# A change to a kernel

A Trainium2 kernel in raw Bass. Each change is traced through the code before it is run; then its result is given, and at the end why.

## The inputs

The reference program's inputs, by name, type and shape:

~~~text
L0_attn_resid: float32 [4, 512, 512]
L0_attn_Wq: float32 [512, 512]
L0_attn_Wk: float32 [512, 128]
L0_attn_Wv: float32 [512, 128]
L0_attn_Wo: float32 [512, 512]
L0_ffn_W_gate: float32 [1376, 512]
L0_ffn_W_up: float32 [1376, 512]
L0_ffn_W_down: float32 [512, 1376]
~~~

## The kernel

This version passes the check below. Parts that the changes do not touch are left out, as marked.

~~~python
from contextlib import ExitStack
import concourse.bass as bass
from concourse import mybir
F32 = mybir.dt.float32
F32R = mybir.dt.float32r
BF16 = mybir.dt.bfloat16
AXIS = mybir.AxisListType
ALU = mybir.AluOpType
ACT = mybir.ActivationFunctionType
P = 128
B, T, D = 4, 512, 512
NKV, GROUP, DH = 8, 4, 16
F = 1376
TT, KC = T // P, D // P
QT = D // P
KVW = NKV * DH
FT = -(-F // P)
FW = [min(P, F - P * f) for f in range(FT)]
FIRST = (D + 2 * KVW) // (2 * P)
SCALE = float(DH) ** -0.5
EPS = 1e-5
MASKED = -1.0e30
CHUNK_N = [T - P * c for c in range(TT)]
CHUNK_AT = [sum(CHUNK_N[:c]) for c in range(TT + 1)]
HEADS_OF = [min(2, T // n) for n in CHUNK_N]
BANK_AT = [sum(GROUP // h for h in HEADS_OF[:i]) for i in range(TT + 1)]
# ... lines 27 to 40 stand in the diff
SUMS_SLOT, INVERSE_SLOT = 7, 12
WO_HI, WO_LO, O_LOAD, CTX_SCALE, CTX_HI, CTX_LO = 2, 4, 2, 5, 6, 7
LAST_SLOT = {9: ("W", 0), 13: ("W", 1), 17: ("W", 2), 21: ("W", 3), 25: ("T", 0), 26: ("T", 1), 27: ("T", 2),
             28: ("T", 3)}
MEAN_AFTER, NORMAL_AFTER = 2, 3
FFN_LOAD, FFN_HI, FFN_LO = 14, 19, 25
ROTATE_AFTER, HI_AFTER, LO_AFTER = 1, 3, 4
# ... lines 48 to 60 left out
PRE_BANKS = 1 + S_BANKS
def positive(count):
    return not isinstance(count, int) or count > 0
def last_in_bank(k):
    if k >= S_BANKS:
        return k - S_BANKS
    return max(n for n in range(BANKS_OF) if n % S_BANKS == k) - BANKS_OF
class Handover:
    def __init__(self, nc, ctx):
        def sb(name, shape, dt=F32):
            return ctx.enter_context(nc.sbuf_tensor(name, shape, dt))
        def sem(name):
            return ctx.enter_context(nc.semaphore(name))
        self.wo = [sb(f"wo_{p}", [P, KC, D], F32R) for p in ("hi", "lo")]
        self.w = [sb(f"w_{p}", [P, KC, D + 2 * KVW], F32R) for p in ("hi", "lo")]
# ... lines 76 to 80 left out
        self.xt = [sb(f"xt_{p}", [P, KC, T], F32R) for p in ("hi", "lo")]
        self.ident = sb("ident", [P, P])
# ... lines 83 to 98 left out
def load_o(sp, d, to, b, t):
    o = d["o"][b].rearrange("g (j s w) t -> s (g j) w t", j=GROUP, s=2)[0]
    for c in range(KC):
        heads, at = slice(P // DH * c, P // DH * (c + 1)), slice(P * t, P * (t + 1))
        sp.dma_start(to.o_in[:, t % 2, c], o[heads, :, at]).then_inc(to.o_loaded[t % 2], DMA)
        sp.dma_start(to.inverse[:, t % 2, c], d["inverse"][b, heads, at].unsqueeze(1).broadcast_to(
# ... lines 105 to 133 left out
def row_sums(d, b):
    return d["o"][b].rearrange("g (j s w) (k t) -> s w (g j) k t", j=GROUP, s=2, k=TT)[1, 0]
def row_inverses(d, b):
    return d["inverse"][b].rearrange("h (k t) -> (h k) t", k=TT)
def phase_1(nc, d, to):
    with ExitStack() as ctx:
        def sb(name, shape, dt=F32):
            return ctx.enter_context(nc.sbuf_tensor(name, shape, dt))
        def psum(name, shape):
            return ctx.enter_context(nc.psum_tensor(name, shape, F32))
# ... lines 144 to 151 stand in the diff
        w_hi, w_lo = to.w
        x_in, xn, (xt_hi, xt_lo) = to.x, to.xn, to.xt
        stats = sb("stats", [P, TT, 6])
        mean_var = sb("mean_var", [P, TT, 2])
        var_eps = sb("var_eps", [P, TT])
        rstd = sb("rstd", [P, TT])
        carrier = sb("carrier", [P, 2, TT])
        rot_c = sb("rot_c", [P, 2, T])
        rot_s = sb("rot_s", [P, 2, T])
        r_hi = sb("r_hi", [P, 2, T], F32R)
        r_lo = sb("r_lo", [P, 2, T], F32R)
# ... lines 163 to 172 stand in the diff
        sums = sb("sums", [P, P])
        w_raw = probs[:].rearrange("p r j t -> p (r j t)")[:, 0:KC * (D + 2 * KVW)].rearrange("p (c n) -> p c n", c=KC)
        ps_s = psum("ps_s", [P, S_BANKS, T])
        ps_t = psum("ps_t", [P, S_BANKS, T])
        ps_o = psum("ps_o", [P, T])
        ps_d = psum("ps_d", [P, T])
        def dense_bank(unit):
            if isinstance(unit, int) and unit < PRE_DENSE and unit % PRE_BANKS:
                return ps_t[:, unit % PRE_BANKS - 1]
            return ps_d[:]
        consts_ready = sem("consts_ready")
        const_step = sem("const_step")
        rows_cleared = sem("rows_cleared")
# ... lines 186 to 205 left out
        rows_staged = [sem(f"rows_staged{r}") for r in range(RING)]
        scores_ready = sem("scores_ready")
# ... lines 208 to 210 left out
        m_staged = [sem(f"m_staged{r}") for r in range(2)]
        scores_t_ready = sem("scores_t_ready")
# ... lines 213 to 218 left out
        wo_split = sem("wo_split")
        ffn_loaded = sem("first_ffn_loaded")
        ffn_hi_ready = sem("first_ffn_hi_ready")
        sums_loaded = sem("sums_loaded")
        inverse_ready = sem("inverse_ready")
        inverse_stored = sem("inverse_stored")
        o_stored = [sem(f"o_stored{r}") for r in range(2)]
# ... lines 226 to 231 stand in the diff
            return o_sb[:, g % 2]
        def first_ctx(t):
            return [part[:, t % 2].rearrange("p (c t) -> p c t", c=QT) for part in (r_hi, r_lo)]
        def w_unit(t):
            return LAST_UNIT0 + LAST_NO[[s for s, u in LAST_SLOT.items() if u == ("W", t)][0]]
        block = ctx.enter_context(nc.Block())
        @block.sync
        def _(sp):
# ... lines 240 to 243 left out
            for at, name, width in ((D, "wk", KVW), (0, "wq", D), (D + KVW, "wv", KVW)):
                sp.dma_start(w_raw[:, :, at:at + width],
# ... lines 246 to 249 left out
            def copy_raw(n):
                name = ("wg", "wu", "wd")[n // 4]
                rows = d[name].shape[0] // 4
                at = slice(rows * (n % 4), rows * (n % 4 + 1))
                sp.dma_start(d[name + "_raw"][at], d[name][at]).then_inc(raw_copied, DMA)
            def store_rotated(b, k):
                sp.wait_ge(r_lo_ready, N_ROPE * b + k + 1)
                to = d["k_parts"][b] if k == 0 else d["q_parts"][b, P // DH * (k - 1):P // DH * k]
                for part, tile in enumerate((r_hi, r_lo, r_hi) if k == 0 else (r_hi, r_hi, r_lo)):
                    sp.dma_start(to[:, part], tile[:, k % 2, :].bitcast(F32)).then_inc(r_stored[k], DMA)
            def stage_rows(b, g, n):
                used = BANKS_OF * (n - RING + 1)
                if not isinstance(used, int):
                    sp.compute_val(used)
                if g == 0:
                    sp.wait_ge(r_stored[0], R_STORE * (b + 1))
                if g % 2 == 0:
                    sp.wait_ge(r_stored[1 + g // 2], R_STORE * (b + 1))
                if positive(used):
                    sp.wait_ge(scores_t_ready, used)
# ... lines 270 to 283 stand in the diff
                to_dram = d["o"][b, g] if g >= 0 else d["o"][b - 1, NKV - 1]
                sp.dma_start(to_dram, o_tile(b, g)).then_inc(to.last_o_stored if last else o_stored[g % 2], DMA)
            def load_sums(b):
                for stored in o_stored:
                    sp.wait_ge(stored, DMA * NKV // 2 * (b + 1))
                sp.dma_start(sums[:], row_sums(d, b)).then_inc(sums_loaded, DMA)
            def store_inverse(b):
                sp.wait_ge(inverse_ready, b + 1)
                sp.dma_start(row_inverses(d, b), sums[:]).then_inc(inverse_stored, DMA)
            def prepare_batch_0(slot):
# ... lines 294 to 299 left out
                if slot == FFN_LOAD:
                    sp.wait_ge(dense_ready, LAST_UNIT0)
                    for at, name in ((0, "wg_raw"), (FIRST * P, "wu_raw")):
                        sp.dma_start(w_lo[:, :, at:at + FIRST * P].bitcast(F32),
# ... lines 304 to 310 left out
                kind, t = LAST_SLOT.get(slot - 2, "--")
                if kind == "W" and t + 2 < TT:
                    sp.wait_ge(dense_evacuated, LAST_UNIT0 + LAST_NO[slot - 2] + 1)
                    load_residual(sp, d, to, 0, t + 2)
            def iteration(b, has_next):
# ... lines 316 to 318 left out
                unit0 = UNITS * b + PRE_UNITS
                number = UNIT_NO if has_next else LAST_NO
                for slot in range(TT * NKV):
                    g, i = slot // TT, slot % TT
                    if i == 0 and g + 3 < NKV:
                        stage_rows(b, g + 3, NKV * b + g + 3)
                    if i == 0 and g + 3 >= NKV and has_next:
# ... lines 326 to 332 stand in the diff
                    if not positive(b) and i >= 2 and g < 6:
                        copy_raw(2 * g + i - 2)
                    if positive(b) and slot == SUMS_SLOT:
                        load_sums(b - 1)
                    if positive(b) and slot == INVERSE_SLOT + 1:
                        store_inverse(b - 1)
                    if not has_next:
# ... lines 340 to 342 left out
            sp.wait_ge(rows_cleared, 2 * RING)
# ... lines 344 to 356 left out
            for r, stored in enumerate(o_stored):
# ... lines 358 to 360 left out
            sp.wait_ge(inverse_stored, DMA * (B - 1))
        @block.gpsimd
        def _(pool):
            pool.memset(half[:], -0.5)
            pool.memset(eps[:], EPS)
            pool.memset(v_ones[:], 1.0)
            pool.memset(ident[:], 0.0)
# ... lines 368 to 378 stand in the diff
                nc.gpsimd.tensor_tensor(var_eps[:], mean_var[:, :, 1], eps[:], ALU.add).then_inc(var_ready, 1)
                pool.wait_ge(var_ready, b + 1)
                nc.gpsimd.tensor_tensor(rstd[:], var_eps[:], half[:], ALU.pow).then_inc(rstd_ready, 1)
            def rotate(b, k, unit):
                r = k % 2
                pool.wait_ge(dense_evacuated, unit + 1)
                nc.gpsimd.tensor_tensor(rot_s[:, r], rot_s[:, r], sin[:], ALU.mult).then_inc(rope_sin, 1)
# ... lines 386 to 393 stand in the diff
            def mask_probs(b, g, c):
                n = NKV * b + g
                pool.wait_ge(exp_done, BANKS_OF * n + BANK_AT[c + 1])
                nc.gpsimd.tensor_tensor(carrier[:, g % 2, c:c + 1], half[:, 0:1], half[:, 0:1], ALU.add)
                diagonal = probs[:, g % 2, :, CHUNK_AT[c]:CHUNK_AT[c] + P]
                nc.gpsimd.affine_select(out=diagonal, in_=diagonal, compare_op=ALU.is_ge, fill=0.0, base=0,
                                        pattern=[[0, GROUP], [1, P]], channel_multiplier=-1).then_inc(probs_masked, 1)
            def iteration(b, has_next):
                for slot in range(TT * NKV):
                    if has_next and slot == MEAN_SLOT:
                        layernorm_scale(b + 1)
                    kind, t = LAST_SLOT.get(slot - MEAN_AFTER, "--")
                    if not has_next and kind == "W":
                        tile_rstd(pool, to, t)
                    kind, k = UNIT_SLOT.get(slot - ROTATE_AFTER, "--")
                    if has_next and kind == "R":
# ... lines 410 to 415 left out
        def _(act):
# ... lines 417 to 431 left out
                act.wait_ge(dense_ready, unit + 1)
                act.wait_ge(dense_evacuated, unit)
                nc.scalar.copy(v_next[:].rearrange("p t n -> p (t n)"), dense_bank(unit)).then_inc(dense_evacuated, 1)
            def v_place(b, unit):
                act.wait_ge(dense_evacuated, unit + 1)
                nc.scalar.copy(v_ones[:, :, :, 0:DH].rearrange("p t h w -> p (t h) w"),
                               v_next[:].rearrange("p t (h w) -> p (t h) w", w=DH)).then_inc(v_ready, 1)
# ... lines 439 to 445 stand in the diff
                for u in range(GROUP // heads):
                    n = BANKS_OF * (NKV * b + g) + BANK_AT[c] + u
                    if c == 0 and u == 0:
                        if positive(NKV * b + g - 1):
# ... lines 450 to 456 stand in the diff
                act.wait_ge(pv_done, NKV * b + g + 1)
                if positive(NKV // 2 * b + g // 2):
                    act.wait_ge(o_stored[g % 2], DMA * (NKV // 2 * b + g // 2))
                nc.scalar.copy(o_tile(b, g), ps_o[:]).then_inc(o_evacuated, 1)
            def first_ctx_high(t):
                if t < 2:
                    act.wait_ge(r_stored[N_ROPE - 1 - t], R_STORE * B)
# ... lines 464 to 466 left out
            def iteration(b, has_next):
                unit0 = UNITS * b + PRE_UNITS
                slots, number = (UNIT_SLOT, UNIT_NO) if has_next else (LAST_SLOT, LAST_NO)
                for slot in range(TT * NKV):
                    g, i = slot // TT, slot % TT
                    kind, k = slots.get(slot - 1, "--")
                    if kind == "T":
                        xt_high(unit0 + number[slot - 1], k)
                    if kind == "V":
                        v_features(unit0 + number[slot - 1])
                    if kind == "U":
# ... lines 478 to 484 stand in the diff
                    exponentials(b, g, i)
                    kind, k = slots.get(slot - HI_AFTER, "--")
                    if kind == "R":
                        rotated_high(b + 1, k)
                    if not has_next and (slot - CTX_HI) % TT == 0 and 0 <= slot - CTX_HI < TT * TT:
                        first_ctx_high((slot - CTX_HI) // TT)
                    if not has_next and WO_HI <= slot < WO_HI + KC:
# ... lines 492 to 504 left out
            for c in range(KC):
                nc.scalar.copy(w_hi[:, c, 0:D], w_raw[:, c, 0:D]).then_inc(w_hi_ready, 1)
            for kc in range(KC):
                xt_high(kc, kc)
            act.wait_ge(w_loaded["wv"], DMA)
            nc.scalar.copy(w_hi[:, :, D + KVW:], w_raw[:, :, D + KVW:]).then_inc(w_hi_ready, 1)
            for k in range(N_ROPE - 1):
                rotated_high(0, k)
            v_features(KC + N_ROPE)
            rotated_high(0, N_ROPE - 1)
            v_evacuate(KC + N_ROPE + 1)
            act.wait_ge(consts_ready, 1)
            v_place(0, KC + N_ROPE + 1)
            max_evacuate(0, 0, PRE_UNITS - 1)
            iteration(0, True)
            with act.Fori(1, B - 1) as b:
                iteration(b, True)
            iteration(B - 1, False)
        @block.vector
        def _(dve):
            swap = [(p + DH // 2) % DH + DH * (p // DH) for p in range(32)]
            def layernorm_stats(b, t):
# ... lines 527 to 539 left out
            def rope_cos(b, k, unit):
# ... lines 541 to 543 left out
                elif positive(b):
# ... lines 545 to 547 left out
            def rope_swap(k, unit):
                nc.vector.stream_shuffle(rot_s[:, k % 2], dense_bank(unit), swap).then_inc(dense_evacuated, 1)
            def rotated_low(b, k):
                r = k % 2
                dve.wait_ge(r_hi_ready, N_ROPE * b + k + 1)
                nc.vector.tensor_tensor(r_lo[:, r], rot_c[:, r], r_hi[:, r].bitcast(F32),
                                        ALU.subtract).then_inc(r_lo_ready, 1)
# ... lines 555 to 572 stand in the diff
                nc.vector.tensor_tensor(lo.bitcast(F32R), raw, hi, ALU.subtract).then_inc(m_split, 1)
            def invert_sums(b):
                dve.wait_ge(sums_loaded, DMA * (b + 1))
                if positive(b):
                    dve.wait_ge(inverse_stored, DMA * b)
                nc.vector.reciprocal(sums[:], sums[:]).then_inc(inverse_ready, 1)
            def split_wo(c):
# ... lines 580 to 585 left out
            def first_residual(t):
                dve.wait_ge(dense_ready, w_unit(t) + 1)
                add_residual(dve, to, 0, t, ps_d[:], x_in).then_inc(dense_evacuated, 1)
# ... lines 589 to 596 left out
            def next_work(b, slot, unit0):
                work = []
                kind, k = UNIT_SLOT.get(slot - 1, "--")
                if kind == "T":
                    work.append(lambda: xt_low(b + 1, k, unit0 + UNIT_NO[slot - 1]))
                elif kind == "R":
                    work.append(lambda: rope_cos(b + 1, k, unit0 + UNIT_NO[slot - 1]))
                    work.append(lambda: rope_swap(k, unit0 + UNIT_NO[slot - 1]))
                kind, split = UNIT_SLOT.get(slot - LO_AFTER, "--")
                if kind == "R":
# ... lines 607 to 609 left out
                for at, step in ((STATS_SLOT, layernorm_stats), (APPLY_SLOT, layernorm_apply)):
                    if 0 <= slot - at < TT // 2:
                        for t in range(2 * (slot - at), 2 * (slot - at) + 2):
                            work.append(lambda step=step, t=t: step(b + 1, t))
                return work
            def batch_0_work(slot):
# ... lines 616 to 620 left out
                for at, step in ((CTX_SCALE, lambda t: scale_ctx(dve, to, 0, t)),
                                 (CTX_LO, lambda t: ctx_low(dve, to, 0, t, first_ctx(t)))):
                    if (slot - at) % TT == 0 and 0 <= slot - at < TT * TT:
                        work.append(lambda step=step, t=(slot - at) // TT: step(t))
                kind, k = LAST_SLOT.get(slot - 1, "--")
                if kind == "T":
                    work.append(lambda: xt_low(B, k, LAST_UNIT0 + LAST_NO[slot - 1]))
                for after, step in ((1, first_residual), (1, first_statistics), (MEAN_AFTER, first_mean),
                                    (NORMAL_AFTER, first_normalise)):
                    kind, t = LAST_SLOT.get(slot - after, "--")
                    if kind == "W":
                        work.append(lambda step=step, t=t: step(t))
                return work
            def iteration(b, has_next):
                unit0 = UNITS * b + PRE_UNITS
                for slot in range(TT * NKV):
# ... lines 637 to 640 left out
                    if positive(b) and slot == INVERSE_SLOT:
                        others.append(lambda: invert_sums(b - 1))
                    if has_next or g < NKV - 2:
                        row_max(NKV * b + g + 2, g, i, others)
                        others = others[GROUP // HEADS_OF[i]:]
# ... lines 646 to 648 left out
                        work()
            def split_w(n, lo, raw, hi):
                dve.wait_ge(w_hi_ready, n)
                nc.vector.tensor_tensor(lo, raw, hi.bitcast(F32), ALU.subtract).then_inc(w_split, 1)
            def first_rotate(k):
                dve.wait_ge(dense_evacuated, KC + k + 1)
                nc.vector.tensor_tensor(rot_s[:, k], rot_s[:, k], sin[:], ALU.mult).then_inc(rope_sin, 1)
# ... lines 656 to 662 stand in the diff
            layernorm_mean()
            split_w(1, w_lo[:, :, D:D + KVW], w_raw[:, :, D:D + KVW], w_hi[:, :, D:D + KVW])
            for t in range(TT):
                layernorm_apply(0, t)
            for c in range(KC // 2):
                split_w(2 + c, w_lo[:, c, 0:D], w_raw[:, c, 0:D], w_hi[:, c, 0:D])
            for kc in range(KC):
# ... lines 670 to 677 left out
            rope_cos(0, 1, KC + 1)
            rope_swap(1, KC + 1)
            first_rotate(1)
            rotated_low(0, 0)
            rotated_low(0, 1)
            for k in range(2, N_ROPE):
                if k >= 4:
                    rotated_low(0, k - 2)
                rope_cos(0, k, KC + k)
                rope_swap(k, KC + k)
            dve.wait_ge(consts_ready, 1)
            row_max(0, 0, 0, [lambda: rotated_low(0, N_ROPE - 2)])
            row_max(0, 0, 1)
            row_max(0, 0, 2, [lambda: rotated_low(0, N_ROPE - 1)])
            row_max(0, 0, 3)
            split_max(0, 0)
            for i in range(TT):
                row_max(1, 1, i)
            split_max(1, 1)
            iteration(0, True)
            with dve.Fori(1, B - 1) as b:
# ... lines 699 to 701 left out
        def _(pe):
            PRODUCTS = ((0, 0), (0, 1), (1, 0))
            W, X = (w_hi, w_lo), (xt_hi, xt_lo)
            def bank_free(unit, piece):
                read = unit - PRE_BANKS + 1 if isinstance(unit, int) and unit < PRE_DENSE else unit
                if piece == 0 and positive(read):
                    pe.wait_ge(dense_evacuated, read)
            def transposed_x(b, kc, unit, t):
# ... lines 710 to 712 left out
                mm = nc.tensor.transpose(dense_bank(unit)[:, P * t:P * (t + 1)], xn[:, t, P * kc:P * (kc + 1)], ident[:])
                if t == TT - 1:
                    mm.then_inc(dense_ready, 1)
            def project(kind, k, unit, c):
                at = D + KVW if kind == "V" else D if k == 0 else P * (k - 1)
                if kind == "R" and k == 0 and c == 0:
                    pe.wait_ge(dense_evacuated, unit)
                bank_free(unit, c)
                for n, (w, x) in enumerate(PRODUCTS):
                    mm = nc.tensor.matmul(dense_bank(unit), W[w][:, c, at:at + P], X[x][:, c, :], start=(c == 0 and n == 0),
                                          stop=(c == KC - 1 and n == 2))
                if c == KC - 1:
                    mm.then_inc(dense_ready, 1)
            def transposed_v(unit, t):
# ... lines 727 to 729 left out
                mm = nc.tensor.transpose(dense_bank(unit)[:, KVW * t:KVW * (t + 1)], v_t[:, P * t:P * (t + 1)],
                                         ident[0:KVW, 0:KVW])
                if t == TT - 1:
                    mm.then_inc(dense_ready, 1)
            def first_out(t, unit, c):
# ... lines 735 to 738 left out
                for n, (x, w) in enumerate(PRODUCTS):
                    mm = nc.tensor.matmul(ps_d[:], first_ctx(t)[x][:, c, :], to.wo[w][:, c, :],
                                          start=(c == 0 and n == 0), stop=(c == KC - 1 and n == 2))
                if c == KC - 1:
                    mm.then_inc(dense_ready, 1)
            def dense(b, kind, k, unit, piece):
                if kind == "T":
                    transposed_x(b, k, unit, piece)
                elif kind == "W":
                    first_out(k, unit, piece)
                elif kind == "U":
# ... lines 750 to 792 stand in the diff
                if c == 0:
                    if positive(n):
                        pe.wait_ge(o_evacuated, n)
                    if g == 0:
                        pe.wait_ge(v_ready, b + 1)
                for j in range(GROUP):
                    mm = nc.tensor.matmul(ps_o[32 * j:32 * j + 2 * DH, P * c:T], v_ones[:, c, g % NKV, :],
                                          probs[:, g % 2, j, CHUNK_AT[c]:CHUNK_AT[c + 1]],
                                          start=(c == 0), stop=(c == TT - 1))
                if c == TT - 1:
                    mm.then_inc(pv_done, 1)
            def iteration(b, has_next):
                unit0 = UNITS * b + PRE_UNITS
                slots, number = (UNIT_SLOT, UNIT_NO) if has_next else (LAST_SLOT, LAST_NO)
# ... lines 807 to 830 stand in the diff
            for unit in range(PRE_DENSE - 1):
                kind = "T" if unit < KC else "R" if unit < KC + N_ROPE else "V"
                if unit in split_for:
                    pe.wait_ge(w_split, split_for[unit])
                for piece in range(4):
# ... lines 836 to 843 stand in the diff
                    if (g, i) == (1, 0):
                        transposed_max(0, 0, PRE_UNITS - 1)
            iteration(0, True)
            with pe.Fori(1, B - 1) as b:
                iteration(b, True)
            iteration(B - 1, False)
WO_SLOT = 3
def ring_units(has_next):
# ... lines 852 to 858 left out
    return {u: n for n, u in enumerate(units)}
BANKS = 4
# ... lines 861 to 863 left out
def phase_2(nc, d, to):
    with ExitStack() as ctx:
        def sb(name, shape, dt=F32):
            return ctx.enter_context(nc.sbuf_tensor(name, shape, dt))
        def sem(name):
            return ctx.enter_context(nc.semaphore(name))
        wg = [sb(f"wg_{p}", [P, KC, F - FIRST * P], F32R) for p in ("hi", "lo")]
        wu = [sb(f"wu_{p}", [P, KC, F - FIRST * P], F32R) for p in ("hi", "lo")]
        wd = [sb(f"wd_{p}", [P, FT, D], F32R) for p in ("hi", "lo")]
        wo, y, xn, xt = to.wo, to.x, to.xn, to.xt
        ctx_t = [sb(f"ctx_{p}", [P, KC, P], F32R) for p in ("hi", "lo")]
        h = sb("h", [P, 2, T])
        sums = to.x_res[:, 1, 0:P]
        h_parts = [sb(f"h_{p}", [P, 2, T], F32R) for p in ("hi", "lo")]
        bank = [ctx.enter_context(nc.psum_tensor(f"bank{k}", [P, T], F32)) for k in range(BANKS)]
        ps_y = ctx.enter_context(nc.psum_tensor("ps_y", [P, TT, D], F32))
# ... lines 880 to 914 left out
        def _(sp):
# ... lines 916 to 918 left out
            def load_next_residual(b, t):
                if positive(TT * (b - 1) + t - 1):
                    sp.wait_ge(x1_ready, TT * (b - 1) + t - 1)
                load_residual(sp, d, to, b, t)
            def load_ffn(f):
                m, at = FW[f], P * (f - FIRST)
                for w, name in ((wg, "wg_raw"), (wu, "wu_raw")) if f >= FIRST else ():
                    sp.dma_start(w[1][:, :, at:at + m].bitcast(F32),
# ... lines 927 to 932 left out
            def iteration(b, has_next):
                if positive(b):
# ... lines 935 to 937 left out
                if has_next:
                    if not positive(b):
# ... lines 940 to 972 left out
        def _(act):
            def split_ffn_hi(f):
                act.wait_ge(ffn_loaded[f], DMA * (splits(f + 1) - splits(f)))
                m, at = FW[f], P * (f - FIRST)
                for w in (wg, wu) if f >= FIRST else ():
                    nc.scalar.copy(w[0][:, :, at:at + m], w[1][:, :, at:at + m].bitcast(F32)).then_inc(ffn_hi_ready, 1)
                nc.scalar.copy(wd[0][0:m, f], wd[1][0:m, f].bitcast(F32)).then_inc(ffn_hi_ready, 1)
            def ctx_hi(b, t):
                n = TT * (b - 1) + t
                if positive(n):
                    act.wait_ge(wo_done, n)
                ctx_high(act, to, b, t, ctx_t)
            def xt_hi(b, kc, units):
                act.wait_ge(xt_done, KC * (b - 1) + kc + 1)
                nc.scalar.copy(xt[0][:, kc], bank[units["T", kc] % BANKS][:]).then_inc(xt_hi_ready, 1)
            def iteration(b, has_next):
                units = RING_FULL if has_next else RING_LAST
                first = isinstance(b, int) and b == 0
                for f in range(FT):
                    n, m, r = FT * b + f, FW[f], f % 2
                    act.wait_ge(gate_ready, n + 1)
                    if not first or f >= 2:
                        act.wait_ge(h_lo_ready, FT * b if f < 2 else n - 1)
                    nc.scalar.activation(h[0:m, r], bank[units["gate", f] % BANKS][0:m, :], ACT.Silu
                                         ).then_inc(silu_done, 1)
                    act.wait_ge(h_ready, n + 1)
                    if not first or f >= 2:
                        act.wait_ge(down_done, DOWNS * b + max(f - 1, 0))
                    nc.scalar.copy(h_parts[0][0:m, r], h[0:m, r]).then_inc(h_hi_ready, 1)
                    if first and f + 2 < FT:
# ... lines 1003 to 1015 left out
        def _(dve):
            def split_ffn_lo(f):
                m, at = FW[f], P * (f - FIRST)
                for k, w in enumerate((wg, wu) if f >= FIRST else ()):
                    dve.wait_ge(ffn_hi_ready, splits(f) + k + 1)
                    nc.vector.tensor_tensor(w[1][:, :, at:at + m], w[1][:, :, at:at + m].bitcast(F32),
                                            w[0][:, :, at:at + m].bitcast(F32), ALU.subtract).then_inc(ffn_split, 1)
# ... lines 1023 to 1025 left out
            def residual(b, t, units):
                n = TT * (b - 1) + t
                dve.wait_ge(wo_done, n + 1)
                add_residual(dve, to, b, t, bank[units["wo", t] % BANKS][:], xn).then_inc(x1_ready, 1)
# ... lines 1030 to 1034 left out
            def xt_lo(b, kc, units):
                k = units["T", kc] % BANKS
                dve.wait_ge(xt_hi_ready, KC * (b - 1) + kc + 1)
                nc.vector.tensor_tensor(xt[1][:, kc], bank[k][:], xt[0][:, kc].bitcast(F32),
                                        ALU.subtract).then_inc(xt_ready, 1)
            def iteration(b, has_next):
                units = RING_FULL if has_next else RING_LAST
                first = isinstance(b, int) and b == 0
                for f in range(FT):
# ... lines 1044 to 1050 left out
                    nc.vector.tensor_tensor(h[0:m, r], h[0:m, r], bank[units["up", f] % BANKS][0:m, :],
# ... lines 1052 to 1057 left out
                    if first and f + 2 < FT:
# ... lines 1059 to 1071 left out
                if positive(b):
# ... lines 1073 to 1085 left out
        def _(pe):
            PRODUCTS = ((0, 0), (0, 1), (1, 0))
            def three_products(out, weights, moving, chunks):
                for c in range(chunks):
                    for n, (w, m) in enumerate(PRODUCTS):
                        mm = nc.tensor.matmul(out, weights(w, c), moving(m, c), start=(c == 0 and n == 0),
                                              stop=(c == chunks - 1 and n == 2))
                return mm
            def wait_bank(unit, units, b):
# ... lines 1095 to 1098 left out
                elif positive(b):
# ... lines 1100 to 1110 left out
            def project_out(b, t, units, at):
                unit = units["wo", t]
                pe.wait_ge(to.ctx_lo_ready, TT * b + t + 1)
                wait_bank(unit, units, at)
                three_products(bank[unit % BANKS][:], lambda w, c: ctx_t[w][:, c, :], lambda m, c: wo[m][:, c, :],
                               KC).then_inc(wo_done, 1)
            def transposed_x(b, kc, units, at):
                unit = units["T", kc]
                pe.wait_ge(xn_ready, TT * b)
                wait_bank(unit, units, at)
                for t in range(TT):
                    mm = nc.tensor.transpose(bank[unit % BANKS][:, P * t:P * (t + 1)],
                                             xn[:, t, P * kc:P * (kc + 1)], to.ident[:])
                mm.then_inc(xt_done, 1)
            def down(b, f):
                n, m, r = FT * b + f, FW[f], f % 2
                if not positive(b):
# ... lines 1128 to 1131 left out
                for t in range(TT):
                    for k, (w, p) in enumerate(PRODUCTS):
                        mm = nc.tensor.matmul(ps_y[:, t], h_parts[w][0:m, r, P * t:P * (t + 1)], wd[p][0:m, f, :],
                                              start=(f == 0 and k == 0), stop=(f == FT - 1 and k == 2))
                    if f == FT - 1 or t == TT - 1:
                        mm.then_inc(down_done, 1)
            def iteration(b, has_next):
                units = RING_FULL if has_next else RING_LAST
                first = isinstance(b, int) and b == 0
                if positive(b):
                    pe.wait_ge(xt_ready, KC * b)
                for f in range(FT):
                    m = FW[f]
                    if first and f >= FIRST:
                        pe.wait_ge(ffn_split, splits(f + 1) - 1)
                    for name, weights, ready in (("gate", gate_weights, gate_ready), ("up", up_weights, up_ready)):
                        unit = units[name, f]
                        wait_bank(unit, units, b)
                        three_products(bank[unit % BANKS][0:m, :], lambda q, c: weights(q, c, f),
# ... lines 1151 to 1168 left out
def rope_tables():
    import numpy as np
    f = np.float32
    theta, factor, lo, hi, length = 500000.0, 32.0, 1.0, 4.0, 1024
    at = np.arange(0, DH, 2, dtype=f) / f(DH)
    freq = f(1.0 / (2.0 * np.pi)) * np.power(f(theta), -at)
    low, high = f(lo / length), f(hi / length)
    scaled = np.where(freq < low, freq / f(factor), freq)
    smooth = np.clip((f(length) * freq - f(lo)) / f(hi - lo), f(0), f(1))
# ... lines 1178 to 1181 left out
    heads = P // DH
    return (np.tile(np.concatenate([cos, cos]), (heads, 1)).astype(f),
            np.tile(np.concatenate([-sin, sin]), (heads, 1)).astype(f))
def kernel(L0_attn_resid, L0_attn_Wq, L0_attn_Wk, L0_attn_Wv, L0_attn_Wo, L0_ffn_W_gate, L0_ffn_W_up,
# ... lines 1186 to 1195 left out
    for name, a in given.items():
        a = np.ascontiguousarray(a)
        arrays[f"in_{name}"] = a
        d[name] = nc.dram_tensor(f"in_{name}", a.shape, F32, kind="ExternalInput").ap()
    for name, shape in (("q_parts", (B, D // DH, 3, DH, T)), ("k_parts", (B, NKV, 3, DH, T)),
                        ("o", (B, NKV, P, T)), ("inverse", (B, NKV * GROUP, T)), ("x1", (B, T, D)),
                        ("wo_raw", (D, D)), ("wg_raw", (D, F)), ("wu_raw", (D, F)), ("wd_raw", (F, D))):
        d[name] = nc.dram_tensor(f"scratch_{name}", shape, F32, kind="Internal").ap()
    d["out"] = nc.dram_tensor("out", (B, T, D), F32, kind="ExternalOutput").ap()
# ... lines 1205 to 1207 left out
~~~

## The check

Each version is built for the chip and then run in the instruction-level simulator with its race detector on. The run must end, and the outputs must be finite and agree with the reference within bounds. A version can fail by a data race, a semaphore race, a deadlock, NaN or inf, wrong values, a read of memory that it has not written, or a refusal by the build. The simulator fills memory that was never written with NaN and refuses most reads of bytes that still belong to an earlier tile. The race detector takes semaphore waits and drains, with what follows from them, as order. Queue order serves between TensorE's matmuls and transposes, except in the row-tile case below; on another engine it does not order a compute instruction's write after an earlier compute instruction's read, whatever the distance. It also counts as data races, when nothing orders them, two engines on one PSUM bank and 32-partition quadrant, reads included; two matmuls from different row tiles of one tiling mode into one bank and quadrant; and two Pool instructions in which different Q7 cores both read or both write the same 16 partitions, the cores being counted from each operand's start partition. A wait on an engine's compute instruction covers its earlier compute instructions. Most reads of SBUF or PSUM bytes last written under another tensor's name are refused, padding included.

## Change 1, to the kernel above

~~~diff
--- before.py
+++ after.py
@@ -27,14 +27,14 @@
 BANKS_OF = BANK_AT[TT]
 S_BANKS = 3
 ROWS = 3 * DH
-PAIR = 2 * ROWS
-PAIR_M = PAIR + 2
+HALF = P // 2
+PAIRS = GROUP // 2
+ROWS_M = ROWS + 2
 RING = 4
 DMA = 16
-MAX_AFTER = 3
-PV_LAG, PV_AFTER = 3, (2, 1, 0, 1)
-T_AFTER = 3
-PIECE_AFTER = ((1, 1, 2, 3), (1, 3, 3, 3), (1, 1, 2, 3), (3, 3, 3, 3))
+PV_SLOT = {1: (-1, (2, 3)), 3: (0, (0, 1))}
+PV_EVACUATE = 2
+PIECE_AFTER = ((0, 0, 1, 1), (1, 1, 1, 1), (0, 0, 1, 1), (1, 1, 1, 1))
 STATS_SLOT, MEAN_SLOT, APPLY_SLOT = 1, 3, 4
 UNIT_SLOT = {6: ("T", 0), 7: ("T", 1), 9: ("T", 2), 10: ("T", 3), 11: ("R", 0), 13: ("R", 1),
              15: ("R", 2), 17: ("V", 0), 18: ("R", 3), 21: ("U", 0), 22: ("R", 4)}
@@ -144,8 +144,8 @@
         def sem(name):
             return ctx.enter_context(nc.semaphore(name))
         ident = to.ident
-        ident_b = sb("ident_b", [P, P], BF16)
-        mask_q = sb("mask_q", [P, GROUP, P], BF16)
+        ident_b = sb("ident_b", [P, 2, P], BF16)
+        mask_q = sb("mask_q", [P, 2, PAIRS, P], BF16)
         half, eps = to.half, to.eps
         cos = sb("cos", [P, T])
         sin = sb("sin", [P, T])
@@ -163,10 +163,10 @@
         v_t = sb("v_t", [KVW, T])
         v_next = sb("v_next", [P, TT, KVW])
         v_ones = sb("v_ones", [P, TT, NKV, 2 * DH])
-        q_rows = [sb(f"q_rows{r}", [PAIR_M, GROUP, T]) for r in range(RING)]
-        k_rows = [sb(f"k_rows{r}", [PAIR_M, T]) for r in range(RING)]
+        q_rows = [sb(f"q_rows{r}", [HALF + ROWS_M, PAIRS, T]) for r in range(RING)]
+        k_rows = [sb(f"k_rows{r}", [P, T]) for r in range(RING)]
         m_raw = sb("m_raw", [P, 2, TT * GROUP])
-        m_parts = sb("m_parts", [P, 2, 2, GROUP, TT])
+        m_parts = sb("m_parts", [P, 2, 2, 2, PAIRS, TT])
         m_t = [sb(f"m_t{r}", [2 * GROUP * TT, P]) for r in range(2)]
         probs = sb("probs", [P, 2, GROUP, CHUNK_AT[TT]])
         o_sb = sb("o_sb", [P, 2, T])
@@ -226,6 +226,7 @@
         LAST_UNIT0 = UNITS * (B - 1) + PRE_UNITS
         R_STORE = 3 * DMA
         ROW_DMAS = 4 * DMA
+        M_DMAS = 2 * DMA
         def o_tile(b, g):
             if isinstance(b, int) and b == B - 1 and g == NKV - 1:
                 return to.o_in[:, 1].rearrange("p c t -> p (c t)")
@@ -270,14 +271,15 @@
                 r = g % RING
                 heads = d["q_parts"][b, GROUP * g:GROUP * (g + 1)].rearrange("(i s) p w t -> s (p w) i t", s=2)
                 for s in range(2):
-                    sp.dma_start(q_rows[r][ROWS * s:ROWS * (s + 1), s:GROUP:2, :], heads[s]
-                                 ).then_inc(rows_staged[r], DMA)
+                    sp.dma_start(q_rows[r][HALF * s:HALF * s + ROWS], heads[s]).then_inc(rows_staged[r], DMA)
                 for s in range(2):
-                    sp.dma_start(k_rows[r][ROWS * s:ROWS * (s + 1), :],
+                    sp.dma_start(k_rows[r][HALF * s:HALF * s + ROWS],
                                  d["k_parts"][b, g].rearrange("p w t -> (p w) t")).then_inc(rows_staged[r], DMA)
             def stage_max(g, unit):
                 sp.wait_ge(dense_evacuated, unit + 1)
-                sp.dma_start(q_rows[g % RING][PAIR:PAIR_M], m_t[g % 2][:]).then_inc(m_staged[g % 2], DMA)
+                for s in range(2):
+                    sp.dma_start(q_rows[g % RING][HALF * s + ROWS:HALF * s + ROWS_M],
+                                 m_t[g % 2][GROUP * TT * s:GROUP * TT * (s + 1)]).then_inc(m_staged[g % 2], DMA)
             def store_o(b, g):
                 sp.wait_ge(o_evacuated, NKV * b + g + 1)
                 last = isinstance(b, int) and b == B - 1 and g == NKV - 1
@@ -326,7 +328,7 @@
                         stage_rows(b + 1, g + 3 - NKV, NKV * b + g + 3)
                     if i == 1 and (has_next or g < NKV - 1):
                         stage_max(g + 1, unit0 + number[slot - 1])
-                    if i == PV_LAG - 1 and (g >= 1 or positive(b)):
+                    if i == PV_EVACUATE and (g >= 1 or positive(b)):
                         store_o(b, g - 1)
                     if has_next and UNIT_SLOT.get(slot - LO_AFTER, "-")[0] == "R":
                         store_rotated(b + 1, UNIT_SLOT[slot - LO_AFTER][1])
@@ -368,11 +370,24 @@
             pool.memset(ident_b[:], 0.0)
             pool.memset(mask_q[:], 0.0).then_inc(const_step, 1)
             pool.wait_ge(const_step, 1)
-            for tile in (ident, ident_b):
-                nc.gpsimd.affine_select(out=tile[:], in_=tile[:], compare_op=ALU.not_equal, fill=1.0, base=0,
-                                        pattern=[[-1, P]], channel_multiplier=1)
-            nc.gpsimd.affine_select(out=mask_q[:], in_=mask_q[:], compare_op=ALU.is_ge, fill=MASKED, base=0,
-                                    pattern=[[0, GROUP], [-1, P]], channel_multiplier=1).then_inc(consts_ready, 1)
+            nc.gpsimd.affine_select(out=ident[:], in_=ident[:], compare_op=ALU.not_equal, fill=1.0, base=0,
+                                    pattern=[[-1, P]], channel_multiplier=1)
+            nc.gpsimd.affine_select(out=ident_b[:, 0], in_=ident_b[:, 0], compare_op=ALU.not_equal, fill=1.0, base=0,
+                                    pattern=[[-1, P]], channel_multiplier=1)
+            for turn in (HALF, -HALF):
+                nc.gpsimd.affine_select(out=ident_b[:, 1], in_=ident_b[:, 1], compare_op=ALU.not_equal, fill=1.0,
+                                        base=turn, pattern=[[-1, P]], channel_multiplier=1).then_inc(const_step, 1)
+                pool.wait_ge(const_step, 2 if turn > 0 else 3)
+            for h in range(2):
+                nc.gpsimd.affine_select(out=mask_q[:, h], in_=mask_q[:, h], compare_op=ALU.is_ge, fill=MASKED,
+                                        base=-HALF * h, pattern=[[0, PAIRS], [-1, P]], channel_multiplier=1
+                                        ).then_inc(const_step, 1)
+            pool.wait_ge(const_step, 5)
+            pool.memset(mask_q[0:HALF, 1], 0.0).then_inc(const_step, 1)
+            pool.wait_ge(const_step, 6)
+            nc.gpsimd.affine_select(out=mask_q[0:HALF, 1], in_=mask_q[0:HALF, 1], compare_op=ALU.is_ge, fill=MASKED,
+                                    base=HALF, pattern=[[0, PAIRS], [-1, P]], channel_multiplier=1
+                                    ).then_inc(consts_ready, 1)
             pool.wait_ge(consts_ready, 1)
             def layernorm_scale(b):
                 pool.wait_ge(ln_mean, TT * (b + 1))
@@ -386,8 +401,6 @@
                 pool.wait_ge(rope_sin, N_ROPE * b + k + 1)
                 nc.gpsimd.tensor_tensor(rot_c[:, r], rot_c[:, r], rot_s[:, r], ALU.add).then_inc(rope_done, 1)
             layernorm_scale(0)
-            for r in range(RING):
-                pool.memset(q_rows[r][0:PAIR], 0.0).then_inc(rows_cleared, 1)
             pool.wait_ge(tables_loaded, 2 * DMA)
             for k in range(2, N_ROPE):
                 rotate(0, k, KC + k)
@@ -439,7 +452,7 @@
             def max_evacuate(b, g, unit):
                 act.wait_ge(dense_ready, unit + 1)
                 if not isinstance(b, int) or b >= 1 or g >= 2:
-                    act.wait_ge(m_staged[g % 2], DMA * (NKV // 2 * b + g // 2))
+                    act.wait_ge(m_staged[g % 2], M_DMAS * (NKV // 2 * b + g // 2))
                 nc.scalar.copy(m_t[g % 2][:], ps_d[0:2 * GROUP * TT, 0:P]).then_inc(dense_evacuated, 1)
             def exponentials(b, g, c):
                 heads = HEADS_OF[c]
@@ -450,7 +463,7 @@
                             act.wait_ge(pv_done, NKV * b + g - 1)
                     act.wait_ge(scores_t_ready, n + 1)
                     nc.scalar.activation(
-                        probs[:, g % 2, heads * u:heads * (u + 1), CHUNK_AT[c]:CHUNK_AT[c + 1]],
+                        probs[:, g % 2, u:GROUP:GROUP // heads, CHUNK_AT[c]:CHUNK_AT[c + 1]],
                         ps_t[:, (BANK_AT[c] + u) % S_BANKS, 0:heads * CHUNK_N[c]].rearrange("p (j t) -> p j t", j=heads),
                         ACT.Exp, scale=SCALE).then_inc(exp_done, 1)
             def o_evacuate(b, g):
@@ -478,7 +491,7 @@
                         v_evacuate(unit0 + number[slot - 1])
                     if i == 1 and (has_next or g < NKV - 1):
                         max_evacuate(b, g + 1, unit0 + number[slot - 1])
-                    if i == PV_LAG - 1 and (g >= 1 or positive(b)):
+                    if i == PV_EVACUATE and (g >= 1 or positive(b)):
                         o_evacuate(b, g - 1)
                         if g == 0:
                             v_place(b, unit0 - UNITS + V_NO)
@@ -555,18 +568,18 @@
             def row_max(n, g, i, between=()):
                 heads, width = HEADS_OF[i], CHUNK_N[i]
                 for u in range(GROUP // heads):
-                    at = GROUP * (TT - 1 - i) + heads * u
+                    at = GROUP * (TT - 1 - i)
                     dve.wait_ge(scores_ready, BANKS_OF * n + BANK_AT[i] + u + 1)
                     nc.vector.tensor_reduce(
-                        out=m_raw[:, g % 2, at:at + heads], op=ALU.max, axis=AXIS.X,
+                        out=m_raw[:, g % 2, at + u:at + GROUP:GROUP // heads], op=ALU.max, axis=AXIS.X,
                         in_=ps_s[:, (BANK_AT[i] + u) % S_BANKS, 0:heads * width].rearrange("p (j t) -> p j t", j=heads)
                     ).then_inc(max_done, 1)
                     if u < len(between):
                         between[u]()
             def split_max(n, g):
                 r = g % 2
-                raw = m_raw[:, r, :].rearrange("p (q j) -> p j q", j=GROUP)
-                hi, lo = m_parts[:, r, 0], m_parts[:, r, 1]
+                raw = m_raw[:, r, :].rearrange("p (q i s) -> p s i q", s=2, i=PAIRS)
+                hi, lo = m_parts[:, r, :, 0], m_parts[:, r, :, 1]
                 dve.wait_ge(max_done, BANKS_OF * (n + 1))
                 nc.vector.tensor_copy(hi.bitcast(F32R), raw).then_inc(m_hi_ready, 1)
                 dve.wait_ge(m_hi_ready, n + 1)
@@ -656,7 +669,8 @@
                 dve.wait_ge(rope_sin, k + 1)
                 nc.vector.tensor_tensor(rot_c[:, k], rot_c[:, k], rot_s[:, k], ALU.add).then_inc(rope_done, 1)
             for r in range(RING):
-                nc.vector.memset(k_rows[r][PAIR:PAIR_M], -1.0).then_inc(rows_cleared, 1)
+                for s in range(2):
+                    nc.vector.memset(k_rows[r][HALF * s + 32:HALF * (s + 1)], -1.0).then_inc(rows_cleared, 1)
             for t in range(TT):
                 layernorm_stats(0, t)
             dve.wait_ge(ln_stats, TT)
@@ -750,43 +764,54 @@
                     transposed_v(unit, piece)
                 else:
                     project(kind, k, unit, piece)
-            def scores(b, g, i, j):
+            def scores(b, g, i, pair):
                 n = NKV * b + g
                 r, q = g % RING, TT - 1 - i
                 heads, width = HEADS_OF[i], CHUNK_N[i]
-                u, place = j // heads, j % heads
-                if i == 0 and j == 0:
+                place = pair if heads == 2 else 0
+                first = 0 if heads == 2 else 2 * pair
+                if i == 0 and pair == 0:
                     pe.wait_ge(rows_staged[r], ROW_DMAS * (NKV // RING * b + g // RING + 1))
-                before = BANKS_OF * n + last_in_bank(BANK_AT[i] + u) + 1
+                before = BANKS_OF * n + last_in_bank(BANK_AT[i] + first + 1) + 1
                 if place == 0 and positive(before):
                     pe.wait_ge(max_done, before)
-                bank = ps_s[:, (BANK_AT[i] + u) % S_BANKS, 0:heads * width].rearrange("p (j t) -> p j t", j=heads)
-                nc.tensor.matmul(bank[:, place], q_rows[r][0:PAIR, j, P * q:P * (q + 1)].bitcast(F32R),
-                                 k_rows[r][0:PAIR, 0:width].bitcast(F32R), start=(place == 0), stop=False)
+                banks = [ps_s[:, (BANK_AT[i] + first + s) % S_BANKS, 0:heads * width].rearrange("p (j t) -> p j t", j=heads)
+                         for s in range(2)]
+                for s, bank in enumerate(banks):
+                    rows = slice(HALF * s, HALF * s + ROWS)
+                    nc.tensor.matmul(bank[:, place], q_rows[r][rows, pair, P * q:P * (q + 1)].bitcast(F32R),
+                                     k_rows[r][rows, 0:width].bitcast(F32R), start=(place == 0), stop=False)
                 if place == heads - 1:
-                    nc.tensor.matmul(bank[:, :, P * q:width], ident_b[:], mask_q[:, 0:heads, :], start=False, stop=True
-                                     ).then_inc(scores_ready, 1)
+                    for h in range(2):
+                        for s, bank in enumerate(banks):
+                            rows = slice(HALF * s, HALF * (s + 1))
+                            mm = nc.tensor.matmul(bank[:, :, P * q:width], ident_b[rows, h], mask_q[rows, h, 0:heads, :],
+                                                  start=False, stop=(h == 1))
+                            if h == 1:
+                                mm.then_inc(scores_ready, 1)
             def transposed_max(n, g, unit):
                 pe.wait_ge(m_split, n + 1)
                 bank_free(unit, 0)
-                nc.tensor.transpose(ps_d[0:2 * GROUP * TT, 0:P], m_parts[:, g % 2].rearrange("p w j q -> p (w j q)"),
+                nc.tensor.transpose(ps_d[0:2 * GROUP * TT, 0:P], m_parts[:, g % 2].rearrange("p s w i q -> p (s w i q)"),
                                     ident[:]).then_inc(dense_ready, 1)
-            def scores_t(b, g, c, j):
+            def scores_t(b, g, c, pair):
                 n = NKV * b + g
                 r = g % RING
                 heads, width = HEADS_OF[c], CHUNK_N[c]
-                if (j + 1) % heads:
+                if pair + 1 < heads:
                     return
-                u = j // heads
-                if c == 0 and j == 0:
-                    pe.wait_ge(m_staged[g % 2], DMA * (NKV // 2 * b + g // 2 + 1))
-                before = BANKS_OF * n + last_in_bank(BANK_AT[c] + u) + 1
+                first = 0 if heads == 2 else 2 * pair
+                if c == 0 and pair == 0:
+                    pe.wait_ge(m_staged[g % 2], M_DMAS * (NKV // 2 * b + g // 2 + 1))
+                before = BANKS_OF * n + last_in_bank(BANK_AT[c] + first + 1) + 1
                 if positive(before):
                     pe.wait_ge(exp_done, before)
-                nc.tensor.matmul(ps_t[:, (BANK_AT[c] + u) % S_BANKS, 0:heads * width],
-                                 k_rows[r][:, P * c:P * (c + 1)].bitcast(F32R),
-                                 q_rows[r][:, heads * u:heads * (u + 1), P * c:T].bitcast(F32R), start=True, stop=True
-                                 ).then_inc(scores_t_ready, 1)
+                for s in range(2):
+                    rows = slice(HALF * s, HALF * s + ROWS_M)
+                    moving = q_rows[r][rows, 0:PAIRS, P * c:T] if heads == 2 else q_rows[r][rows, pair, P * c:T]
+                    nc.tensor.matmul(ps_t[:, (BANK_AT[c] + first + s) % S_BANKS, 0:heads * width],
+                                     k_rows[r][rows, P * c:P * (c + 1)].bitcast(F32R), moving.bitcast(F32R),
+                                     start=True, stop=True).then_inc(scores_t_ready, 1)
             def weighted_v(b, g, c):
                 n = NKV * b + g
                 pe.wait_ge(probs_masked, TT * n + c + 1)
@@ -807,24 +832,28 @@
                 for slot in range(TT * NKV):
                     g, i = slot // TT, slot % TT
                     kind, k = slots.get(slot, "--")
-                    for j in range(GROUP):
-                        if has_next or g < NKV - 2:
-                            scores(b, g + 2, i, j)
-                        scores_t(b, g, i, j)
-                        before, c = divmod(slot - PV_LAG, TT)
-                        if j == PV_AFTER[c] and (before >= 0 or positive(b)):
-                            weighted_v(b, before, c)
-                        if i == 0 and j == MAX_AFTER and (has_next or g < NKV - 1):
+                    after, chunks = PV_SLOT.get(i, (0, ()))
+                    for pair in range(PAIRS):
+                        pairs = (pair,) if HEADS_OF[i] == 1 else (0, 1) if pair == 0 else ()
+                        for p in pairs:
+                            if has_next or g < NKV - 2:
+                                scores(b, g + 2, i, p)
+                        for p in pairs:
+                            scores_t(b, g, i, p)
+                        if pair == 0 and (g + after >= 0 or positive(b)):
+                            for c in chunks:
+                                weighted_v(b, g + after, c)
+                        if i == 0 and pair == 1 and (has_next or g < NKV - 1):
                             transposed_max(NKV * b + g + 1, g + 1, unit0 + number[slot])
-                        if kind == "T" and j == T_AFTER:
+                        if kind == "T" and pair == 1:
                             for t in range(TT):
                                 transposed_x(b + 1, k, unit0 + number[slot], t)
                         elif kind in ("R", "V", "U", "W"):
                             for piece in range(4):
-                                if PIECE_AFTER[i][piece] == j:
+                                if PIECE_AFTER[i][piece] == pair:
                                     dense(b + 1, kind, k, unit0 + number[slot], piece)
                 if not has_next:
-                    for c in range(TT - PV_LAG, TT):
+                    for c in PV_SLOT[1][1]:
                         weighted_v(b, NKV - 1, c)
             pe.wait_ge(consts_ready, 1)
             split_for = {KC: 1, KC + 1: KC + 1, KC + N_ROPE: KC + 2}
@@ -836,8 +865,8 @@
                     dense(0, kind, unit - KC if kind == "R" else unit, unit, piece)
             for g in range(2):
                 for i in range(TT):
-                    for j in range(GROUP):
-                        scores(0, g, i, j)
+                    for pair in range(PAIRS):
+                        scores(0, g, i, pair)
                     if (g, i) == (0, TT - 1):
                         for t in range(TT):
                             transposed_v(PRE_DENSE - 1, t)
~~~

### Trace

1. The hunks in order.
- Constants: PAIR and PAIR_M give way to HALF=64, PAIRS=2, ROWS_M=50. PV_SLOT and PIECE_AFTER reschedule PE.
- `ident_b` and `mask_q` gain a half axis. `q_rows` becomes [114,2,512], `k_rows` [128,512], and `m_parts` [P,2,2,2,2,4].
- M_DMAS=32.
- `stage_rows` and `stage_max` write partitions 64s onward.
- SP and ACT evacuate/store conditions are renamed.
- Pool constants are rebuilt with `const_step` up to 6, and the `q_rows` memsets go.
- `max_evacuate` waits in M_DMAS; `exponentials` writes strided heads.
- `row_max` and `split_max` are re-indexed.
- DVE clears `k_rows` in two pieces per slot.
- `scores` and `scores_t` use row halves over `ps_s` and `ps_t`; `transposed_max` into `ps_d` flattens s,w,i,q.
- The PE slot loop and its prologue run by pairs.

2. Head order. CHUNK_N = 512,384,256,128; HEADS_OF = 1,1,2,2; BANK_AT = 0,4,8,10,12. `"(i s) p w t -> s (p w) i t"` puts head 2i+s in half s, index i. With one head per bank, u = 2*pair+s is the head. With two, bank u=s and place i is head 2i+s. `probs[:, g % 2, u:GROUP:GROUP // heads, ...]` takes {u}, or {u, u+2}: agreement. `m_raw[..., at + u:at + GROUP:...]` lands on 4q+head in the same way.

3. Does the max reach the right row? Raw "(q i s)" matches 4q+2i+s. Hi and lo are `m_parts[:, r, :, 0]` and `[:, r, :, 1]`, both s,i,q. The transpose flattens s,w,i,q to 32 columns, so `m_t` row = 16s+8w+4i+q. DMA s copies 16 x 128 = 2048 elements into rows 64s+48 and 64s+49, each [2,512], also 2048: w is the row, i the pair, and q with p the column. The subtraction has three free dims on raw; the Trainium skill describes the tensor-tensor layout as three 3-D patterns, and partitions are carried apart. It fits.

4. Is every operand row written? `scores` reads q and k rows 0:48 and 64:112, staged by four DMAs, matching ROW_DMAS. `scores_t` reads 0:50 and 64:114. q rows 48,49,112,113 come from `stage_max`. k rows 48,49,112,113 come from the memsets of 32:64 and 96:128 to -1. No product reads rows 50:64, so the removed zeroing was only for the old interleaved zero blocks.

5. The memsets overlap the staged k rows 32:48 and 96:112. Which lands last? DVE gives 4*2 = 8 increments, Pool none, and SP has `sp.wait_ge(rows_cleared, 2 * RING)` = 8. All eight must finish. The first `stage_rows` calls stand among unprinted lines after that wait. Starts 32 and 96 with 32 partitions are ordinary quadrants.

6. Pool constants. The first memsets give `const_step` 1, the turned identities 2 and 3, the mask halves 4 and 5, the partial memset 6; waits stand at 1,2,3,5,6. The identity with base 64 sets column p+64, and base -64 sets p-64. Mask h=0 masks n>p. h=1 with base -64 masks n>p-64, right for p≥64. For p<64 it is reset to zero and masks n>p+64. Each Pool operand starts at partition 0, so the core split stays aligned. The last select raises `consts_ready`, after the rest, and PE waits for it first.

7. Mask product. For s=0, partitions 0:64 give output rows 0:64 with h=0 and 64:128 with h=1. For s=1, h=0 gives rows 64:128 and h=1 gives 0:64. Every row gets exactly one mask. Column range P*q:width is 128 wide in every i, e.g. 384:512. Other terms are zero times a finite -1e30. All bits are set there: the first place has start, and with two heads place 1 is written before the mask.

8. Could two row tiles meet in one bank? Within a bank's use, scores and both masks use only half s. Bank 0 takes u=0 (half 0), then u=3 (half 1). PE waits `max_done` at last_in_bank(3)+1 = 1, which follows DVE's read of u=0. Others: k=5 needs 3, k=7 needs 5, k=9 needs 7, k=11 needs 9. Each covers both banks of the pair. At the next group k=1 needs 12n-1, covering local indices 9 and 10 of group n-1, the last users of banks 0 and 1. `scores_t` has the same counts on `exp_done`.

9. Can a wait be met by the other half's increment? `scores_ready` is raised for s=0, then s=1, from different row tiles. The Trainium skill's tensor-engine page states that concurrent tiles' matmuls start and end in program order, so the count names the bank. Per group 4+4+2+2 = 12 increments remain, for `scores_t_ready` too. `before` for n=0, k=1 is -1, so the first `scores_t` has no exp wait, though `ps_t` held prologue dense units; its `m_staged` wait follows ACT's max evacuation and `m_split`, behind those evacuations.

10. `m_staged`. Each staging adds 32. g=0 is awaited at 32, and g=2's evacuation waits 32 before overwriting `m_t`. A wait for g cannot be filled by g+2, whose DMAs follow that evacuation. At a middle trip b=1, g=0: evacuation waits 32*4 = 128, `scores_t` waits 160. For g=8 of b the evacuation waits 32*(4b+4), the same expression as the next batch.

11. Reuse of `q_rows`. `stage_rows(n)` waits 12*(n-3) transposed scores, so all of group n-4 is finished, including its earlier plain scores. `stage_max` comes after that staging on SP and writes rows disjoint from those `scores` reads.

12. Does the new weighted-v schedule block? At i=3, PE issues c=0,1 of g: the exponentials belong to slots 0 and 1. At i=1 of g+1 it issues c=2,3, from slots 2 and 3. ACT evacuates at i=2, after c=3; the next c=0 at i=3 waits that `o_evacuated`. For g=0 of a later batch, after=-1 gives g=-1, and indices `% NKV` and `% 2` give 7 and 1. `v_place` follows `pv_done` 8b. At b=0 the test suppresses g=-1. The last batch finishes with c=2,3 after the loop. Pool's exact mask slot is left out; chunk 1 is now needed one slot earlier, at slot 3, but even a lag of two slots leaves only DVE work fed by scores already issued before this wait.

13. Dense pieces. Slot 18 is i=2: its first R piece at pair 0 waits for V of slot 17, evacuated by ACT at slot 18 before its exponentials. Slots 13 and 21 wait behind the max of slots 12 and 20, evacuated by ACT at i=1 before exponentials. In the last batch slot 28 carries T3 only, since g=7 has no max. T runs at pair 1, after both score pairs. No cycle appears.

14. Legality and space. Row starts 0 and 64 with 48, 50 or 64 rows fit 64-row tiles, and output widths reach 512 fp32, one bank. `q_rows` shrinks by 4 KiB per partition four times, and `ident_b` adds 256 B. The change takes less SBUF than before.

15. No fault follows from the printed lines. The riskiest access is a `ps_s` bank passing from half 0 to half 1; `pe.wait_ge(max_done, before)` closes it. Residual risk lies in the unprinted Pool mask slot and how the two row tiles' increments are treated. The forecast is a pass.

Verdict before the run: it passes the check (chance of passing: 82 in 100).

### Result

The version passed the check. It also gave the right result on a Trainium2 chip.

## Why change 1 passed

A near version failed with a data race:

~~~text
RaceCondition: Serialization hazard (Pool instruction with Q7 core 4 reading SBUF partitions 64-79 then Pool instruction with Q7 core 0 reading SBUF partitions 64-79): the earlier instruction is Pool instruction #12 and engine Pool is only synchronized with Pool instructions through #10 when the current instruction issues; two Q7 cores both reading, or both writing, the same 16 SBUF partitions at the same time can corrupt data and hang the Pool engine (seen on trn2 hardware). Make the Pool engine wait for the earlier instruction's completion before it issues the current one.
Earlier instruction:
[cut]
~~~

From that version to this one (the hunks that bear on the fault; 5 others are left out):

~~~diff
--- before.py
+++ after.py
@@ -373,13 +372,22 @@
             pool.wait_ge(const_step, 1)
             nc.gpsimd.affine_select(out=ident[:], in_=ident[:], compare_op=ALU.not_equal, fill=1.0, base=0,
-                                    pattern=[[-1, P]], channel_multiplier=1).then_inc(consts_ready, 1)
-            for s in range(2):
-                half_rows = slice(HALF * s, HALF * (s + 1))
-                nc.gpsimd.affine_select(out=ident_b[half_rows], in_=ident_b[half_rows], compare_op=ALU.not_equal, fill=1.0,
-                                        base=0, pattern=[[HALF, 2], [-1, P]], channel_multiplier=1
-                                        ).then_inc(consts_ready, 1)
-                nc.gpsimd.affine_select(out=mask_q[half_rows], in_=mask_q[half_rows], compare_op=ALU.is_ge, fill=MASKED,
-                                        base=0, pattern=[[HALF, 2], [0, PAIRS], [-1, P]], channel_multiplier=1
-                                        ).then_inc(consts_ready, 1)
+                                    pattern=[[-1, P]], channel_multiplier=1)
+            nc.gpsimd.affine_select(out=ident_b[:, 0], in_=ident_b[:, 0], compare_op=ALU.not_equal, fill=1.0, base=0,
+                                    pattern=[[-1, P]], channel_multiplier=1)
+            for turn in (HALF, -HALF):
+                nc.gpsimd.affine_select(out=ident_b[:, 1], in_=ident_b[:, 1], compare_op=ALU.not_equal, fill=1.0,
+                                        base=turn, pattern=[[-1, P]], channel_multiplier=1).then_inc(const_step, 1)
+                pool.wait_ge(const_step, 2 if turn > 0 else 3)
+            for h in range(2):
+                nc.gpsimd.affine_select(out=mask_q[:, h], in_=mask_q[:, h], compare_op=ALU.is_ge, fill=MASKED,
+                                        base=-HALF * h, pattern=[[0, PAIRS], [-1, P]], channel_multiplier=1
+                                        ).then_inc(const_step, 1)
+            pool.wait_ge(const_step, 5)
+            pool.memset(mask_q[0:HALF, 1], 0.0).then_inc(const_step, 1)
+            pool.wait_ge(const_step, 6)
+            nc.gpsimd.affine_select(out=mask_q[0:HALF, 1], in_=mask_q[0:HALF, 1], compare_op=ALU.is_ge, fill=MASKED,
+                                    base=HALF, pattern=[[0, PAIRS], [-1, P]], channel_multiplier=1
+                                    ).then_inc(consts_ready, 1)
+            pool.wait_ge(consts_ready, 1)
             def layernorm_scale(b):
                 pool.wait_ge(ln_mean, TT * (b + 1))
~~~

The place most likely to break is the Pool constant setup, where the identity and mask now need different contents in the two partition halves. The rule comes from the check's text and the message: Q7 cores are counted from an operand's start partition, and two cores must not both read, or both write, the same 16 partitions unordered.

This version builds every constant on operands starting at partition 0. `ident_b[:, 1]` gets its turned diagonals from `base=turn`. The one half-height operand is `mask_q[0:HALF, 1]`, so partitions 64-79 belong to core 4 wherever they are touched. The upper half needs no operand starting at 64, because the full-height select with `base=-HALF * h` already leaves it right.

The near version looped over `half_rows = slice(HALF * s, HALF * (s + 1))`. At s=1 the operand starts at 64, so core 0 reads 64-79. A select starting at 0 and covering all partitions gives those rows to core 4, and no Pool wait stood between. That matches the message: core 4, then core 0, both reading 64-79, with Pool synchronized only through #10. Instruction #12 is likely the full `ident[:]` select and the later one likely the s=1 `ident_b` select; the cut message does not name them. The tensors differ, but the rule counts partitions.

The trace in hindsight. The forecast was right. Step 6 decided it: "Each Pool operand starts at partition 0, so the core split stays aligned" is exactly the property that the near version lacked, though the final step ranked the `ps_s` bank handover as riskier.

Recounting gives `const_step` waits at 1, 2, 3, 5, 6, eight `rows_cleared` increments, `max_done` thresholds 1, 3, 5, 7, 9 and 12n-1, and 128 and 160 on `m_staged`.

Step 5 rested on unprinted `stage_rows` calls, and step 12 guessed at the slot of the Pool mask. The simulator pass settles that neither fails there, along with the last step's doubt about the two row tiles' increments. The chip run gave the right result.

To carry over. When Pool setup is split by partition halves, list each operand's start partition and count the Q7 cores from it. A Pool instruction starting at 64 after an unwaited one starting at 0 that covers the same partitions is a hazard even on different tensors.
